# A change to a kernel

A Trainium2 kernel in raw Bass. Each change is traced through the code before it is run; then its result is given, and at the end why.

## The inputs

From the reference program:

~~~python
kernel_name = 'mk_decoder_postln_d1_seqx_r8_91e4fd'
~~~

The reference program's inputs, by name, type and shape:

~~~text
x: float32 [64, 64, 256]
ctx_2048: float32 [64, 64, 256]
L0_attn_W_Q: float32 [16, 256, 16]
L0_attn_W_K: float32 [16, 256, 16]
L0_attn_W_V: float32 [16, 256, 16]
L0_attn_W_G: float32 [256, 256]
L0_attn_W_O: float32 [256, 256]
L0_attn_gn_weight: float32 [256]
L0_attn_gn_bias: float32 [256]
L0_xattn_Wq: float32 [256, 256]
L0_xattn_Wk: float32 [64, 256]
L0_xattn_Wv: float32 [64, 256]
L0_xattn_Wfc: float32 [256, 256]
L0_xattn_bfc: float32 [256]
L0_ffn_w1: float32 [1024, 256]
L0_ffn_b1: float32 [1024]
L0_ffn_w2: float32 [256, 1024]
L0_ffn_b2: float32 [256]
~~~

## The kernel

This version passes the check below. Parts that the changes do not touch are left out, as marked.

~~~python
from contextlib import ExitStack
import numpy as np
import concourse.bass as bass
from concourse import mybir
from concourse.alu_op_type import AluOpType as ALU
F32 = mybir.dt.float32
F32R = mybir.dt.float32r
BF16 = mybir.dt.bfloat16
ACT = mybir.ActivationFunctionType
AX = mybir.AxisListType
SEQS, SEQ, D = 64, 64, 256
TOKENS = SEQS * SEQ
P = 128
KC = D // P
TB = 256
QK = 2 * KC * TB
TP = TB // P
BS = TB // SEQ
NB = TOKENS // TB
HEADS, HD = 16, 16
HC = HEADS // KC
SPLITS = ((0, 0), (0, 1), (1, 0), (0, 2), (2, 0), (1, 1))
SROWS = len(SPLITS) * HD
XHEADS, XG, XD = 32, 8, 8
XJ = XHEADS // XG
F = 1024
FC = F // P
EPS = 1e-5
ATTN_EPS = 1e-5
LAG_GATE, LAG_CROSS, LAG_FFN = 1, 2, 3
def shape_constants():
    f = np.float32
    half = HD // 2
    xscale = (np.arange(0, HD, 2, dtype=f) + f(0.4 * HD)) / f(1.4 * HD)
    pos = np.arange(SEQ, dtype=f)
    scale = xscale[None, :] ** (pos[:, None] / f(64))
    inv = f(1.0) / f(10000.0) ** (np.arange(half, dtype=f) / f(half))
    angle = pos[:, None] * inv[None, :]
    p = np.arange(P)
    pair = (p % HD) // 2
    sign = np.where(p % 2 == 0, f(-1), f(1))[:, None]
    xpos = np.stack([(np.cos(angle) * scale)[:, pair].T, (np.cos(angle) * (f(1) / scale))[:, pair].T,
                     sign * (np.sin(angle) * scale)[:, pair].T,
                     sign * (np.sin(angle) * (f(1) / scale))[:, pair].T], 1).astype(f)
    gammas = f(1) - np.exp(np.linspace(np.log(1.0 / 32), np.log(1.0 / 64), HEADS)).astype(f)
    b, t = p // SEQ, p % SEQ
    decay = np.zeros((P, HC, KC, P), f)
    lag = (t[None, :] - t[:, None])
    seen = (b[None, :] == b[:, None]) & (lag >= 0)
    for h in range(HC):
        for c in range(KC):
            decay[:, h, c] = np.where(seen, gammas[HC * c + h] ** np.maximum(lag, 0).astype(f), 0)
    small = np.zeros((P, XJ + HC), f)
    for j in range(XJ):
        small[:, j] = (p % 32) // XD == j
    mats = np.zeros((P, 3, P), f)
    mats[:, 0] = np.eye(P)
    for s in range(2):
        mats[:, 1 + s] = (b[:, None] == s) & (t[:, None] == t[None, :])
    ones = np.zeros((P, 2, 32), f)
    for jj in range(2):
        ones[:, jj] = np.arange(32)[None, :] // XD == 2 * jj + b[:, None]
    small[:, XJ:] = (p[:, None] // HD == np.arange(8)[None, :]) / HD
    spread = np.zeros((P, 4, P), f)
    for tc in range(4):
        for h in range(8):
            spread[8 * tc + h, tc] = p // HD == h
    return {"c_spread": spread.reshape(P, -1), "c_xpos": xpos, "c_decay": decay.reshape(P, -1), "c_small": small,
            "c_mats": mats.reshape(P, -1), "c_ones": ones.reshape(P, -1)}
def build(nc, x, ctx, wq, wk, wv, wg, wo, gnw, gnb, xwq, xwk, xwv, xwfc, xbfc, w1, b1, w2, b2,
# ... lines 71 to 74 left out
    scratch = nc.dram_tensor("qk_scratch", (NB, P, 3 * 2 * KC * TB), BF16, kind="Internal").ap()
    qk_blocks = scratch
    qk_heads = scratch.rearrange("n (h d) (a f) -> n d h a f", d=HD, f=KC * TB)
    stack = ExitStack()
    with stack:
        def sb(name, shape, dt=F32):
            return stack.enter_context(nc.sbuf_tensor(name, shape, dt))
        def ps(name, shape, dt=F32):
            return stack.enter_context(nc.psum_tensor(name, shape, dt))
        def sem(name):
            return stack.enter_context(nc.semaphore(name))
        NW = 6
# ... lines 87 to 118 left out
        qk_part = sb("qk_part", [P, 3, 2, KC, TB], BF16)
        qk_st = sb("qk_st", [SROWS, HC, 2, KC, TB], BF16)
        v_par = sb("v_par", [P, 2, TP, D])
        rT = sb("rT", [P, HC, KC, P])
# ... lines 123 to 126 left out
        y_rstd = sb("y_rstd", [P, TP * KC * 8])
        y_rstdT = sb("y_rstdT", [TP * KC * 8, P])
        y_norm = sb("y_norm", [P, KC, TB])
        y_sq = y_norm
        carrier = sb("carrier", [P, 16])
        minus_half = sb("minus_half", [P, TP * KC * 8])
        zT = sb("zT", [P, KC, TB])
        bn6 = sb("bn6", [P, 3, TP, 6])
        bn2 = sb("bn2", [P, 3, TP, 2])
        rstd = sb("rstd", [P, 3, TP])
        x1 = sb("x1", [P, TP, D])
        x1_b = sb("x1_b", [P, TP, D])
        x2 = sb("x2", [P, TP, D])
        x2_b = sb("x2_b", [P, TP, D])
        y_out = sb("y_out", [P, TP, D])
        qx = sb("qx", [P, KC, TB])
        kx = sb("kx", [P, KC, BS, XJ, SEQ])
        vx = sb("vx", [P, TP, XG * XD])
        vx_bd = sb("vx_bd", [P, 2 * TP, XG, 2, 32])
        e_sb = sb("e_sb", [P, XHEADS, SEQ])
        e_max = sb("e_max", [P, XHEADS])
        pT = sb("pT", [P, 4, KC, 2, P])
        oT = sb("oT", [P, TP, KC, P])
        h_sb = sb("h_sb", [P, 2, 2, TB])
        h_hi, h_lo = sb("h_hi", [P, FC, TB], F32R), sb("h_lo", [P, FC, TB], F32R)
        raw = rT[:, :, :, :].rearrange("p h c s -> p (h c s)")\
            .rearrange("p (w k n) -> p w k n", w=4, k=KC)
        raw_xq = ctx_in[:, :, :]
        raw_kv = y_sb[:, :, :].rearrange("p a b -> p (a b)")[:, 0:2 * KC * XG * XD]\
            .rearrange("p (w k n) -> p w k n", w=2, k=KC)
        w1_raw = e_sb[:, :, :].rearrange("p a b -> p (a b)")
        w2_raw = pT[:, :, :, :, :].rearrange("p a b c d -> p (a b c d)")
        bank = [ps(f"bank{k}", [P, 2, 256]) for k in range(4)]
        big = ps("big", [P, 4, 2, 256])
        names = """w_in wf_in c_in late_in bias_in w_split w_quant1 w_quant2 w_abs w_abs_all w_thr w_zero
            w_ge w_acc w_mean x_load c_load x_store qk_swapped qk_stored qk_stacked
            xT cT x1T x2T q xq var k s0a s0b v g rt rx o1 f0 f1 f2 f3 t0a t0b kx_ps vx_ps s1a s1b pv0 f_out t1a t1b
            r0 pv1 vd o2 r1 av0 av
            q_ev k_ev qk_hi qk_mid qk_cos qk_sin qk_sum qk_rem qk_lo
            xTh cTh x1Th x2Th sqd qx_sb v_sb th e0a e0b e1a e1b h0 h1 h2 h3 p0a p1a vx_sb vbd y_ev
            xTl cTl x1Tl x2Tl yn rt_sb veps m0a m0b m1a m1b d0a d0b d1a d1b z gp a1 st1 ag1 x1d
            p0b p1b kx_sb rd0 rd1 o0d o1d a3 st3 ag3 y3d rm0 rm1 a2 st2 ag2 x2d
            gmove x1b x2b ypow ep1 ep2 ep3 po1 po2 po3 yaff hh0 hh1 hh2 hh3 hs0 hs1 hs2 hs3 xres""".split()
        S = {n: sem(n) for n in names}
        block = stack.enter_context(nc.Block())
        def done(eng, name, i, lag=0):
            n = i - lag
            if isinstance(n, int):
                n = min(n, NB - 1)
                if n < 0:
                    return
            eng.wait_ge(S[name], n + 1)
        def freed(eng, i, *users):
            for name, lag in users:
                n = i - lag
                if not isinstance(n, int) or 0 <= n < NB:
                    eng.wait_ge(S[name], n + 1)
                    return
        def iterations(eng, one):
            def act(i):
                return [0 <= i - lag < NB for lag in range(4)]
            for i in range(LAG_FFN + 1):
                one(i, act(i))
            with eng.Fori(0, NB - (LAG_FFN + 1)) as j:
                one(j + (LAG_FFN + 1), [True] * 4)
            for i in range(NB, NB + LAG_FFN):
                one(i, act(i))
        ident = mats[:, 0, :]
        @block.sync
        def _(eng):
            for k, w in enumerate((wq, wk, wv, wg)):
                eng.dma_start(raw[:, k, :, :], w.rearrange("(k p) n -> p k n", p=P)).then_inc(S["w_in"], 16)
            eng.dma_start(raw_xq, xwq.rearrange("(k p) n -> p k n", p=P)).then_inc(S["w_in"], 16)
            for k, w in enumerate((xwk, xwv)):
                eng.dma_start(raw_kv[:, k, :, :], w.rearrange("(k p) n -> p k n", p=P)).then_inc(S["w_in"], 16)
            def partners(src, par):
                return src[par:P:2, :, :, :]
            def one(i, on):
                ret, gate, cross, ffn = on
                if ret:
                    done(eng, "xT", i, 1)
                    eng.dma_start(x_in[:, :, :], x_blocks[i, :, :, :]).then_inc(S["x_load"], 16)
                if isinstance(i, int) and i == 0:
                    for w_raw, w, k in ((w1_raw, w1, KC), (w2_raw, w2, FC)):
                        eng.dma_start(w_raw.rearrange("p (k n) -> p k n", k=k),
                                      w.rearrange("(k p) n -> p k n", p=P)).then_inc(S["wf_in"], 16)
                if gate:
                    n = i - LAG_GATE
                    if isinstance(n, int) and n == 0:
                        eng.wait_ge(S["w_split"], 1)
                    done(eng, "a1", n, 1)
                    eng.dma_start(x_res[:, :, :], x_blocks[n, :, :, :]).then_inc(S["xres"], 16)
                    done(eng, "cT", n, 1)
                    eng.dma_start(ctx_in[:, :, :], ctx_blocks[n, :, :, :]).then_inc(S["c_load"], 16)
                if ret:
                    done(eng, "k_ev", i)
                    done(eng, "q_ev", i)
                    done(eng, "qk_lo", i, 1)
                    for par in range(2):
                        eng.dma_start(partners(qk_swap, par), partners(qk, 1 - par))\
                           .then_inc(S["qk_swapped"], 16)
                    for step, first, last in (("qk_mid", 0, 2), ("qk_lo", 2, 3)):
                        done(eng, step, i)
                        eng.dma_start(qk_blocks[i, :, first * QK:last * QK],
                                      qk_part[:, first:last, :, :, :].rearrange("p a w k t -> p (a w k t)"))\
                           .then_inc(S["qk_stored"], 16)
                        if step == "qk_mid":
                            done(eng, "r1", i, 1)
                        eng.wait_ge(S["qk_stored"], 16 * (2 * i + (1 if first == 0 else 2)))
                        for n, parts in enumerate(SPLITS):
                            if (2 in parts) == (step == "qk_lo"):
                                rows = qk_st[n * HD:(n + 1) * HD, :, :, :, :].rearrange("d h w k t -> d h w (k t)")
                                for w in range(2):
                                    eng.dma_start(rows[:, :, w, :], qk_heads[i, :, :, 2 * parts[w] + w, :])\
                                       .then_inc(S["qk_stacked"], 16)
            iterations(eng, one)
        @block.tensor
        def _(eng):
            def transposes(src, k, step):
                for c in range(KC):
                    for t in range(TP):
                        mm = eng.transpose(bank[k][:, c, t * P:(t + 1) * P],
                                           src[:, t, c * P:(c + 1) * P], ident)
                mm.then_inc(S[step], 1)
            def split_product(o, parts, last, step=None):
                for n, (w, a) in enumerate(parts):
                    mm = eng.matmul(o, w, a, start=(n == 0), stop=(n == len(parts) - 1))
                if last:
                    mm.then_inc(S[step], 1)
            def project(w, hi, lo, k, step):
                for oc in range(KC):
                    cols = slice(oc * P, (oc + 1) * P)
                    parts = [(a[:, w, kc, cols], b[:, kc, :])
                             for a, b in ((w_lo, hi), (w_hi, lo), (w_hi, hi)) for kc in range(KC)]
                    split_product(bank[k][:, oc, :], parts, oc == KC - 1, step)
            def out_rows(act, w, k, step):
                for t in range(TP):
                    for kc in range(KC):
                        mm = eng.matmul(bank[k][:, t, :], act(t, kc), w[:, kc, :],
                                        start=(kc == 0), stop=(kc == KC - 1))
                mm.then_inc(S[step], 1)
            def hidden_out(t, f, step):
                n = 0
                for fc in range(FC):
                    if t == 0 and fc % 2 == 0:
                        done(eng, f"hs{fc // 2}", f)
                    for a in (h_lo, h_hi):
                        mm = eng.matmul(bank[1][:, t, :], a[:, fc, t * P:(t + 1) * P], w2q[:, fc, :],
                                        start=(n == 0), stop=(n == 2 * FC - 1))
                        n += 1
                if step:
                    mm.then_inc(S[step], 1)
            def ret_scores(t, step):
                scores = big[:, :, :, :].rearrange("p a b c -> p (a b c)")
                for h in range(HC):
                    for c in range(KC):
                        toks = slice(t * P, (t + 1) * P)
                        mm = eng.matmul(scores[:, (h * KC + c) * P:(h * KC + c + 1) * P],
                                        qk_st[:, h, 1, c, toks], qk_st[:, h, 0, c, toks],
                                        start=True, stop=True)
                mm.then_inc(S[step], 1)
            def ret_values(t, step):
                for c in range(KC):
                    for par in range(2):
                        for r in range(4):
                            mm = eng.matmul(bank[1][32 * r:32 * r + 32, c, t * P:(t + 1) * P],
                                            v_par[:, par, t, c * P + 32 * r:c * P + 32 * r + 32],
                                            rT[:, 2 * r + par, c, :],
                                            start=(par == 0), stop=(par == 1),
                                            tile_position=(0, 32 * r))
                mm.then_inc(S[step], 1)
            def cross_scores(t, half, step):
                for r in (2 * half, 2 * half + 1):
                    for c in range(KC):
                        rows = slice(32 * r, 32 * r + 32)
                        for b in range(2):
                            tok = (2 * t + b) * SEQ
                            mm = eng.matmul(big[b * SEQ:(b + 1) * SEQ, r, c, :], qx[rows, c, tok:tok + SEQ],
                                            kx[rows, c, 2 * t + b, :, :].rearrange("p j s -> p (j s)"),
                                            start=True, stop=True)
                mm.then_inc(S[step], 1)
            def rstd_spread(g):
                done(eng, "rt_sb", g)
                for t in range(TP):
                    for c in range(KC):
                        mm = eng.matmul(bank[3][:, c, t * P:(t + 1) * P], spread[:, t * KC + c, :],
                                        y_rstdT[:, :], start=True, stop=True)
                mm.then_inc(S["rx"], 1)
            def prob_transposes(half, step):
                for r in (2 * half, 2 * half + 1):
                    for q in range(4):
                        mm = eng.transpose(big[:, r, :, :].rearrange("p a b -> p (a b)")[:, q * P:(q + 1) * P],
                                           e_sb[:, :, :].rearrange("p h s -> p (h s)")
                                           [:, (4 * r + q) * P:(4 * r + q + 1) * P], ident)
                mm.then_inc(S[step], 1)
            def prob_values(t, k, step):
                for c in range(KC):
                    for b in range(2):
# ... lines 325 to 330 left out
                    for jj in range(2):
                        for r in range(4):
                            mm = eng.matmul(bank[k][32 * r:32 * r + 32, 1, c * P:(c + 1) * P],
                                            ones[:, jj, :], pT[:, r, c, jj, :],
                                            start=(jj == 0), stop=(jj == 1), tile_position=(0, 32 * r))
                mm.then_inc(S[step], 1)
            eng.wait_ge(S["c_in"], 16 * 3)
            def one(i, on):
                ret, gate, cross, ffn = on
                g, b, f = i - LAG_GATE, i - LAG_CROSS, i - LAG_FFN
                def feed_forward(u, k):
                    for oc in range(2):
                        fc = 2 * u + oc
                        parts = [(w1q[:, kc, fc * P:(fc + 1) * P], a[:, kc, :])
                                 for a in (x2T_lo, x2T_hi) for kc in range(KC)]
                        split_product(bank[k][:, oc, :], parts, oc == 1, f"f{u}")
                if isinstance(i, int) and i == 1:
                    eng.wait_ge(S["late_in"], 16 * 8)
                    eng.wait_ge(S["w_zero"], 3)
                    eng.wait_ge(S["w_abs"], 2)
                    done(eng, "v_sb", 0)
                    eng.matmul(bank[0][:, 0, 0:2], all_mean[:, :], abs_sum[:, :], start=True, stop=True)\
                       .then_inc(S["w_abs_all"], 1)
                    eng.wait_ge(S["w_thr"], 1)
                if ret:
                    eng.wait_ge(S["x_load"], 16 * i + 16)
                    freed(eng, i, ("a1", 2), ("xTl", 1))
                    transposes(x_in, 2, "xT")
                if gate:
                    done(eng, "rm0", g)
                    ret_scores(1, "r1")
                if gate:
                    freed(eng, g, ("a3", 3), ("gp", 0))
                    ret_values(0, "av0")
                if cross:
                    done(eng, "vx_sb", b)
                    done(eng, "kx_sb", b)
                    for s in range(2):
                        mm = eng.matmul(bank[3][:, 1, s * P:(s + 1) * P], mats[:, 1 + s, :],
                                        vx[:, :, :].rearrange("p t c -> p (t c)"), start=True, stop=True)
                    mm.then_inc(S["vd"], 1)
                if ffn:
# ... lines 373 to 377 left out
                if ret:
                    done(eng, "xTl", i)
                    if isinstance(i, int) and i == 0:
                        eng.wait_ge(S["w_split"], 1)
                    freed(eng, i, ("vbd", 2), ("q_ev", 1))
# ... lines 383 to 390 left out
                if gate:
                    eng.wait_ge(S["c_load"], 16 * g + 16)
                    done(eng, "y_ev", g)
                    transposes(ctx_in, 1, "cT")
                if gate:
                    done(eng, "sqd", g)
                    freed(eng, i, ("q_ev", 0), ("vbd", 2))
                    for t in range(TP):
                        for c in range(KC):
                            mm = eng.matmul(bank[3][:, 0, (t * KC + c) * 8:(t * KC + c + 1) * 8],
                                            y_sq[:, c, t * P:(t + 1) * P], small[:, XJ:],
                                            start=True, stop=True)
                    mm.then_inc(S["var"], 1)
                if ffn:
# ... lines 405 to 418 left out
                if ret:
                    freed(eng, i, ("x2Tl", 3), ("k_ev", 0))
                    for t in range(TP):
                        parts = [(a[:, kc, t * P:(t + 1) * P], w[:, 2, kc, :])
                                 for a, w in ((xT_lo, w_hi), (xT_hi, w_lo), (xT_hi, w_hi))
                                 for kc in range(KC)]
                        split_product(bank[0][:, t, :], parts, t == TP - 1, "v")
                if gate:
                    done(eng, "ypow", g)
# ... lines 428 to 432 left out
                if ffn:
                    if isinstance(f, int) and f == 0:
                        eng.wait_ge(S["w_quant2"], 1)
                    done(eng, "x2Tl", f)
# ... lines 437 to 459 left out
                if cross:
                    done(eng, "p0b", b)
                    cross_scores(1, 1, "s1b")
                if ffn:
                    freed(eng, i, ("gp", 0), ("cTl", 1), ("a3", 4))
                    feed_forward(3, 1)
                if gate:
                    freed(eng, i, ("h2", 3), ("qx_sb", 2), ("xTl", 0))
                    for t in range(TP):
                        parts = [(a[:, kc, t * P:(t + 1) * P], w[:, kc, :])
                                 for a, w in ((cT_lo, wxv_hi), (cT_hi, wxv_lo), (cT_hi, wxv_hi))
                                 for kc in range(KC)]
                        split_product(bank[2][:, 0, t * 64:(t + 1) * 64], parts, t == TP - 1, "vx_ps")
                if ffn:
                    freed(eng, i, ("h3", 3))
                    hidden_out(0, f, None)
                if cross:
                    done(eng, "p0a", b)
                    done(eng, "p0b", b)
                    freed(eng, i, ("h1", 3), ("v_sb", 0), ("o1d", 3))
                    done(eng, "vbd", b)
                    prob_values(0, 0, "pv0")
                if ffn:
                    hidden_out(1, f, "f_out")
                if cross:
                    done(eng, "e1a", b)
                    prob_transposes(0, "t1a")
                if cross:
                    done(eng, "e1b", b)
                    prob_transposes(1, "t1b")
                if gate:
                    done(eng, "z", g)
                    done(eng, "vx_sb", g)
                    out_rows(lambda t, kc: zT[:, kc, t * P:(t + 1) * P], wo_sb, 2, "o1")
                if ret:
                    eng.wait_ge(S["qk_stacked"], 16 * 2 * len(SPLITS) * (i + 1))
                    freed(eng, i, ("p1b", 2), ("rm1", 1))
                    if not (isinstance(i, int) and not cross):
                        done(eng, "p1a", b)
                    ret_scores(0, "r0")
                if cross:
                    done(eng, "p1a", b)
                    done(eng, "p1b", b)
                    done(eng, "o0d", b)
                    prob_values(1, 0, "pv1")
            iterations(eng, one)
        @block.scalar
        def _(eng):
            def copy(o, a):
                return eng.activation(o, a, ACT.Copy)
            eng.dma_start(mats[:, :, :].rearrange("p a b -> p (a b)"), c_mats).then_inc(S["c_in"], 16)
            eng.dma_start(small[:, :], c_small).then_inc(S["c_in"], 16)
            eng.dma_start(xpos[:, :, :].rearrange("p a b -> p (a b)"),
                          c_xpos.rearrange("p a b -> p (a b)")).then_inc(S["c_in"], 16)
            eng.dma_start(decay[:, :], c_decay).then_inc(S["late_in"], 16)
            eng.dma_start(spread[:, :, :].rearrange("p a b -> p (a b)"), c_spread[0:32, :])\
               .then_inc(S["late_in"], 16)
            eng.dma_start(ones[:, :, :].rearrange("p a b -> p (a b)"), c_ones).then_inc(S["late_in"], 16)
            eng.dma_start(wo_sb[:, :, :], wo.rearrange("(k p) n -> p k n", p=P)).then_inc(S["late_in"], 16)
            eng.dma_start(wfc_sb[:, :, :], xwfc.rearrange("(k p) n -> p k n", p=P)).then_inc(S["late_in"], 16)
            eng.dma_start(b1_sb[:, :], b1).then_inc(S["late_in"], 16)
            eng.dma_start(gn_w[:, :], gnw).then_inc(S["late_in"], 16)
            eng.dma_start(gn_b[:, :], gnb).then_inc(S["late_in"], 16)
            def one(i, on):
                ret, gate, cross, ffn = on
                g, b, f = i - LAG_GATE, i - LAG_CROSS, i - LAG_FFN
                def gelu(u, k):
                    done(eng, f"f{u}", f)
                    if u < 2:
                        done(eng, f"hs{u + 2}", f, 1)
                    else:
                        done(eng, f"hs{u - 2}", f)
                    for oc in range(2):
# ... lines 533 to 539 left out
                def exponent(t, half):
                    ab = "ab"[half]
                    done(eng, f"d{t}{ab}", b)
                    rows = e_sb[:, half * XHEADS // 2:(half + 1) * XHEADS // 2, :]
                    eng.activation(rows, rows, ACT.Exp, scale=float(XD) ** -0.5).then_inc(S[f"e{t}{ab}"], 1)
                if ret:
                    done(eng, "xT", i)
# ... lines 547 to 549 left out
                if cross:
                    done(eng, "vd", b)
                    done(eng, "pv1", b, 1)
                    for h in range(2):
                        rows = slice(h * SEQ, (h + 1) * SEQ)
                        src = bank[3][rows, 1, :].rearrange("p (a d) -> p a d", d=XD)
                        for jj in range(2):
                            mm = copy(vx_bd[rows, :, :, jj, (2 * jj + h) * XD:(2 * jj + h + 1) * XD]
                                      .rearrange("p a b d -> p (a b) d"), src)
                    mm.then_inc(S["vbd"], 1)
# ... lines 560 to 573 left out
                    done(eng, "x1T", b)
                    done(eng, "xq", b, 1)
                    copy(x1T_hi[:, :, :], bank[2][:, :, :]).then_inc(S["x1Th"], 1)
                if gate:
                    done(eng, "cT", g)
                    done(eng, "vx_ps", g, 1)
                    copy(cT_hi[:, :, :], bank[1][:, :, :]).then_inc(S["cTh"], 1)
                if ffn:
                    done(eng, "x2T", f)
                    done(eng, "f3", f, 1)
                    copy(x2T_hi[:, :, :], bank[0][:, :, :]).then_inc(S["x2Th"], 1)
                if cross:
                    done(eng, "xq", b)
                    done(eng, "s1b", b, 1)
                    copy(qx[:, :, :], bank[2][:, :, :]).then_inc(S["qx_sb"], 1)
                if ret:
                    done(eng, "g", i)
                    done(eng, "gmove", i, 1)
                    eng.activation(gate_th[:, :, :], bank[1][:, :, :], ACT.Tanh, scale=0.5)\
                       .then_inc(S["th"], 1)
                if cross:
                    exponent(0, 0)
                if ret:
                    done(eng, "v", i)
                    done(eng, "av", i, 1)
                    if isinstance(i, int) and i == 0:
                        eng.wait_ge(S["w_zero"], 3)
                    for par in range(2):
                        cols = [t_[:, :, :].rearrange("p t (h c) -> p (t h) c", c=2 * HD)[:, :, par * HD:par * HD + HD]
                                for t_ in (v_par[:, par, :, :], bank[0][:, :, :])]
                        mm = copy(cols[0], cols[1])
                    mm.then_inc(S["v_sb"], 1)
                if ret:
                    done(eng, "qk_sum", i)
                    if not (isinstance(i, int) and i == 0):
                        eng.wait_ge(S["qk_stored"], 32 * i)
                    copy(qk_part[:, 0, :, :, :], qk[:, :, :, :]).then_inc(S["qk_hi"], 1)
                if cross:
                    exponent(0, 1)
                if ret:
                    done(eng, "qk_rem", i)
                    copy(qk_part[:, 1, :, :, :], qk_swap[:, :, :, :]).then_inc(S["qk_mid"], 1)
                if cross:
                    done(eng, "t0a", b)
                    done(eng, "pv1", b, 1)
                    copy(pT[:, 0:2, :, :, :].rearrange("p r a b c -> p (r a b c)"),
                         big[:, 0:2, :, :].rearrange("p r a b -> p (r a b)")).then_inc(S["p0a"], 1)
                if ffn:
                    if isinstance(f, int) and f == 0:
                        eng.wait_ge(S["late_in"], 16 * 8)
                    gelu(0, 2)
                if ffn:
                    gelu(1, 0)
                    gelu(2, 2)
                    gelu(3, 1)
                if gate:
                    done(eng, "vx_ps", g)
                    done(eng, "vd", g, 1)
                    copy(vx[:, :, :].rearrange("p t c -> p (t c)"), bank[2][:, 0, 0:P]).then_inc(S["vx_sb"], 1)
                    done(eng, "kx_ps", g)
                    done(eng, "s1b", g, 1)
                    for j in range(XJ):
                        mm = eng.activation(kx[:, :, :, j, :], bank[3][:, :, :].rearrange("p c (s t) -> p c s t", t=SEQ),
                                            ACT.Copy, scale=small[:, j:j + 1])
                    mm.then_inc(S["kx_sb"], 1)
                if cross:
                    exponent(1, 0)
                if cross:
                    exponent(1, 1)
                if cross:
                    done(eng, "t1a", b)
# ... lines 645 to 655 left out
                if ffn:
                    done(eng, "y3d", f)
                    eng.dma_start(out_blocks[f, :, :, :], y_out[:, :, :]).then_inc(S["x_store"], 16)
            iterations(eng, one)
            eng.wait_ge(S["x_store"], 16 * NB)
        @block.vector
        def _(eng):
            def bcast(ap, axis, n):
                a = ap.unsqueeze(axis)
                shape = list(a.shape)
                shape[axis] = n
                return a.to_broadcast(shape)
            eng.wait_ge(S["w_in"], 16 * 7)
            v_heads = raw[:, 2, :, :].rearrange("p k (h d) -> p (k h) d", d=HD)
            eng.tensor_reduce(v_mean[:, :], v_heads, AX.X, ALU.add).then_inc(S["w_mean"], 1)
            eng.wait_ge(S["w_mean"], 1)
            eng.tensor_scalar(v_mean[:, :], v_mean[:, :], 1.0 / HD, None, ALU.mult).then_inc(S["w_mean"], 1)
            eng.wait_ge(S["w_mean"], 2)
            eng.tensor_tensor(v_heads, v_heads, bcast(v_mean[:, :], 2, HD), ALU.subtract).then_inc(S["w_mean"], 1)
            eng.wait_ge(S["w_mean"], 3)
            sources = [raw[:, k, :, :] for k in range(4)] + [raw_xq]
            for k, src in enumerate(sources):
                eng.tensor_copy(w_hi[:, k, :, :], src).then_inc(S["w_acc"], 1)
            kx_rep = bcast(raw_kv[:, 0, :, :].rearrange("p k (g d) -> p (k g) d", d=XD), 2, XJ)
            kx_hi = w_hi[:, 5, :, :].rearrange("p k (g j d) -> p (k g) j d", j=XJ, d=XD)
            kx_lo = w_lo[:, 5, :, :].rearrange("p k (g j d) -> p (k g) j d", j=XJ, d=XD)
            eng.tensor_copy(kx_hi, kx_rep).then_inc(S["w_acc"], 1)
            eng.tensor_copy(wxv_hi[:, :, :], raw_kv[:, 1, :, :]).then_inc(S["w_acc"], 1)
            eng.wait_ge(S["w_acc"], 7)
            for k, src in enumerate(sources):
                eng.tensor_tensor(w_lo[:, k, :, :], src, w_hi[:, k, :, :], ALU.subtract)
# ... lines 687 to 689 left out
            def weight_sums():
                eng.wait_ge(S["wf_in"], 16 * 2)
                for k, r_ in enumerate((w1_raw, w2_raw)):
                    eng.tensor_reduce(abs_sum[:, k:k + 1], r_, AX.X, ALU.add, apply_absolute_value=True)\
                       .then_inc(S["w_abs"], 1)
            def thresholds():
                eng.wait_ge(S["w_abs_all"], 1)
                eng.tensor_scalar(thr[:, 0, :], bank[0][:, 0, 0:2], 0.7, None, ALU.mult).then_inc(S["w_thr"], 1)
                eng.wait_ge(S["w_thr"], 1)
                eng.tensor_scalar(thr[:, 1, :], thr[:, 0, :], -1.0, None, ALU.mult).then_inc(S["w_thr"], 1)
            def ternary():
                eng.wait_ge(S["w_thr"], 2)
                for k, (r_, q_, s_) in enumerate((
                        (w1_raw, w1q[:, :, :].rearrange("p a b -> p (a b)"), "w_quant1"),
                        (w2_raw, w2q[:, :, :].rearrange("p a b -> p (a b)"), "w_quant2"))):
                    eng.tensor_scalar(q_, r_, thr[:, 1, k:k + 1], None, ALU.is_le).then_inc(S["w_ge"], 1)
                    eng.wait_ge(S["w_ge"], k + 1)
                    eng.scalar_tensor_tensor(out=q_, in0=r_, scalar=thr[:, 0, k:k + 1], in1=q_,
                                             op0=ALU.is_ge, op1=ALU.subtract).then_inc(S[s_], 1)
            def low_part(o, k, hi, step):
                eng.tensor_tensor(o[:, :, :], bank[k][:, :, :], hi[:, :, :], ALU.subtract).then_inc(S[step], 1)
            def times_tables(a, first, step):
                for w in range(2):
                    rows = a[:, w, :, :].rearrange("p k (s t) -> p (k s) t", t=SEQ)
                    mm = eng.tensor_tensor(rows, rows, bcast(xpos[:, first + w, :], 1, KC * BS), ALU.mult)
                mm.then_inc(S[step], 1)
            def norm_sum(k, psum_bank, residual, y):
                eng.tensor_tensor(y[:, :, :], psum_bank[:, :, :], residual[:, :, :], ALU.add)\
                   .then_inc(S[f"a{k}"], 1)
            def norm_stats(k, y, n):
                done(eng, f"a{k}", n)
                for t in range(TP):
                    mm = eng.bn_stats(bn6[:, k - 1, t, :], y[:, t, :])
                mm.then_inc(S[f"st{k}"], 1)
                done(eng, f"st{k}", n)
                eng.memset(carrier[:, k:k + 1], 0.0)
                for t in range(TP):
                    mm = eng.bn_aggr(bn2[:, k - 1, t, :], bn6[:, k - 1, t, :])
                mm.then_inc(S[f"ag{k}"], 1)
            def norm_apply(k, y, n, y_done):
                done(eng, f"po{k}", n)
                for t in range(TP):
                    mm = eng.tensor_scalar(y[:, t, :], y[:, t, :], bn2[:, k - 1, t, 0:1],
                                           rstd[:, k - 1, t:t + 1], ALU.subtract, ALU.mult)
                mm.then_inc(S[y_done], 1)
            def softmax_shift(t, b, half):
                ab = "ab"[half]
                heads = slice(half * XHEADS // 2, (half + 1) * XHEADS // 2)
                done(eng, f"s{t}{ab}", b)
                rows = big[:, 2 * half:2 * half + 2, :, :].rearrange("p r c (j s) -> p (r c j) s", s=SEQ)
                eng.tensor_reduce(e_max[:, heads], rows, AX.X, ALU.max).then_inc(S[f"m{t}{ab}"], 1)
                done(eng, f"m{t}{ab}", b)
                if t == 0:
                    done(eng, f"t1{ab}", b, 1)
                else:
                    done(eng, f"t0{ab}", b)
                eng.tensor_tensor(e_sb[:, heads, :], rows, bcast(e_max[:, heads], 2, SEQ), ALU.subtract)\
                   .then_inc(S[f"d{t}{ab}"], 1)
            def probs_out(b):
                done(eng, "t0b", b)
                done(eng, "pv1", b, 1)
                eng.tensor_copy(pT[:, 2:4, :, :, :].rearrange("p r a b c -> p (r a b c)"),
                                big[:, 2:4, :, :].rearrange("p r a b -> p (r a b)")).then_inc(S["p0b"], 1)
            def normalize(t, b):
                done(eng, f"pv{t}", b)
                den = bank[0][:, 1, :].rearrange("p (c s) -> p c s", c=KC)
                num = bank[0][:, 0, :].rearrange("p (c s) -> p c s", c=KC)
                done(eng, "o2", b, 1)
                eng.reciprocal(oT[:, t, :, :], den).then_inc(S[f"rd{t}"], 1)
                done(eng, f"rd{t}", b)
                eng.tensor_tensor(oT[:, t, :, :], num, oT[:, t, :, :], ALU.mult).then_inc(S[f"o{t}d"], 1)
            def decayed(t, i):
                done(eng, f"r{t}", i)
                if t == 0:
                    done(eng, "av", i, 1)
                else:
                    done(eng, "av0", i)
                eng.tensor_tensor(rT[:, :, :, :].rearrange("p h c s -> p (h c s)"),
                                  big[:, :, :, :].rearrange("p r c s -> p (r c s)"), decay[:, :],
                                  ALU.mult).then_inc(S[f"rm{t}"], 1)
            def one(i, on):
                ret, gate, cross, ffn = on
                g, b, f = i - LAG_GATE, i - LAG_CROSS, i - LAG_FFN
                if isinstance(i, int) and i == 1:
                    thresholds()
                if ffn:
# ... lines 776 to 814 left out
                if ret:
                    if isinstance(i, int) and i == 0:
                        eng.wait_ge(S["c_in"], 16 * 3)
                    eng.wait_ge(S["qk_swapped"], 32 * i + 32)
                    times_tables(qk, 0, "qk_cos")
                    times_tables(qk_swap, 2, "qk_sin")
# ... lines 821 to 855 left out
                if ffn:
                    done(eng, "f_out", f)
                    done(eng, "x2b", f)
                    if not (isinstance(f, int) and f == 0):
                        eng.wait_ge(S["x_store"], 16 * f)
                    norm_sum(3, bank[1], x2_b, y_out)
                if ffn:
# ... lines 863 to 865 left out
                if gate:
# ... lines 867 to 870 left out
                    norm_sum(1, bank[2], x_res, x1)
                if isinstance(i, int) and i == 1:
                    ternary()
                if isinstance(i, int) and i == 0:
                    weight_sums()
                if ret:
                    if isinstance(i, int) and i == 0:
                        eng.wait_ge(S["late_in"], 16 * 8)
                    decayed(0, i)
            iterations(eng, one)
        @block.gpsimd
        def _(eng):
# ... lines 883 to 889 left out
            def carry(place):
                eng.tensor_tensor(carrier[:, place:place + 1], minus_half[:, 0:1], minus_half[:, 0:1], ALU.add)
            def power(k, n):
                done(eng, f"ag{k}", n)
                done(eng, {1: "x1d", 2: "x2d", 3: "y3d"}[k], n, 1)
                carry(3 + k)
                eng.tensor_scalar(rstd[:, k - 1, :], bn2[:, k - 1, :, 1], EPS, None, ALU.add)\
                   .then_inc(S[f"ep{k}"], 1)
                done(eng, f"ep{k}", n)
                eng.tensor_tensor(rstd[:, k - 1, :], rstd[:, k - 1, :], minus_half[:, 0:TP], ALU.pow)\
                   .then_inc(S[f"po{k}"], 1)
            eng.wait_ge(S["w_zero"], 4)
            eng.wait_ge(S["bias_in"], 32)
            def one(i, on):
                ret, gate, cross, ffn = on
                g, b, f = i - LAG_GATE, i - LAG_CROSS, i - LAG_FFN
                if isinstance(i, int) and i == 1:
                    eng.wait_ge(S["late_in"], 16 * 8)
                if cross:
# ... lines 909 to 914 left out
                    eng.tensor_tensor(y_rstd[:, :], y_var[:, :], minus_half[:, :], ALU.pow)\
                       .then_inc(S["ypow"], 1)
                if cross:
                    done(eng, "x1d", b)
                    done(eng, "a2", b, 1)
                    for t in range(TP):
                        mm = eng.tensor_tensor(x1_b[:, t, :], x1[:, t, :], bfc_sb[:, :], ALU.add)
                    mm.then_inc(S["x1b"], 1)
                if ffn:
                    done(eng, "x2d", f)
                    done(eng, "a3", f, 1)
                    for t in range(TP):
                        mm = eng.tensor_tensor(x2_b[:, t, :], x2[:, t, :], b2_sb[:, :], ALU.add)
                    mm.then_inc(S["x2b"], 1)
                if gate:
                    done(eng, "yn", g)
                    carry(8)
                    for kc in range(KC):
                        mm = eng.tensor_scalar(y_norm[:, kc, :], y_norm[:, kc, :], gn_w[:, kc:kc + 1],
                                               gn_b[:, kc:kc + 1], ALU.mult, ALU.add)
                    mm.then_inc(S["yaff"], 1)
                if gate:
                    done(eng, "yaff", g)
                    done(eng, "gmove", g)
                    done(eng, "o1", g, 1)
                    eng.tensor_tensor(zT[:, :, :], gate_sb[:, :, :], y_norm[:, :, :], ALU.mult)\
                       .then_inc(S["z"], 1)
                def gelu_low(u):
                    part = slice(2 * u, 2 * u + 2)
                    done(eng, f"hh{u}", f)
                    done(eng, "f_out", f, 1)
                    eng.tensor_tensor(h_lo[:, part, :], h_sb[:, u % 2, :, :], h_hi[:, part, :], ALU.subtract)\
                       .then_inc(S[f"hs{u}"], 1)
                if ret:
                    done(eng, "qk_mid", i)
                    eng.tensor_tensor(qk_part[:, 2, :, :, :], qk_swap[:, :, :, :], qk_part[:, 1, :, :, :],
                                      ALU.subtract).then_inc(S["qk_lo"], 1)
                if ffn:
                    gelu_low(0)
                if ffn:
                    gelu_low(1)
                    gelu_low(2)
                    gelu_low(3)
                if ffn:
                    power(3, f)
            iterations(eng, one)
_CONSTS = ("c_xpos", "c_decay", "c_small", "c_mats", "c_ones", "c_spread")
def kernel(x, ctx_2048, L0_attn_W_Q, L0_attn_W_K, L0_attn_W_V, L0_attn_W_G, L0_attn_W_O,
           L0_attn_gn_weight, L0_attn_gn_bias, L0_xattn_Wq, L0_xattn_Wk, L0_xattn_Wv, L0_xattn_Wfc,
           L0_xattn_bfc, L0_ffn_w1, L0_ffn_b1, L0_ffn_w2, L0_ffn_b2):
    import numpy as _np
    import concourse.bacc as _bacc
    from concourse import mybir as _mybir
    from concourse.bass_utils import run_bass_kernel_spmd as _run
    def heads(w):
        return _np.asarray(w).transpose(1, 0, 2).reshape(D, D)
    def columns(v):
        return _np.asarray(v).reshape(-1, P).T
    laid = {
        "x": _np.asarray(x).reshape(TOKENS, D), "ctx": _np.asarray(ctx_2048).reshape(TOKENS, D),
        "wq": heads(L0_attn_W_Q), "wk": heads(L0_attn_W_K), "wv": heads(L0_attn_W_V),
        "wg": _np.asarray(L0_attn_W_G), "wo": _np.asarray(L0_attn_W_O),
        "gnw": columns(L0_attn_gn_weight), "gnb": columns(L0_attn_gn_bias),
        "xwq": _np.asarray(L0_xattn_Wq).T, "xwk": _np.asarray(L0_xattn_Wk).T,
        "xwv": _np.asarray(L0_xattn_Wv).T, "xwfc": _np.asarray(L0_xattn_Wfc).T,
        "xbfc": _np.asarray(L0_xattn_bfc),
        "w1": _np.asarray(L0_ffn_w1).T, "b1": columns(L0_ffn_b1),
        "w2": _np.asarray(L0_ffn_w2).T, "b2": _np.asarray(L0_ffn_b2),
    }
    tables = shape_constants()
    laid.update({name: tables[name] for name in _CONSTS})
    nc = _bacc.Bacc("TRN2", target_bir_lowering=False, num_devices=1)
    arrays, args = {}, []
    for name, a in laid.items():
        a = _np.ascontiguousarray(a)
        arrays[f"in_{name}"] = a
        args.append(nc.dram_tensor(f"in_{name}", a.shape, _mybir.dt.from_np(a.dtype), kind="ExternalInput").ap())
    args.append(nc.dram_tensor("out_0", (TOKENS, D), F32, kind="ExternalOutput").ap())
# ... lines 993 to 996 left out
~~~

## The check

Each version is built for the chip and then run in the instruction-level simulator with its race detector on. The run must end, and the outputs must be finite and agree with the reference within bounds. A version can fail by a data race, a semaphore race, a deadlock, NaN or inf, wrong values, a read of memory that it has not written, or a refusal by the build. The simulator fills memory that was never written with NaN and refuses most reads of bytes that still belong to an earlier tile.

## Change 1, to the kernel above

~~~diff
--- before.py
+++ after.py
@@ -21,6 +21,7 @@
 HC = HEADS // KC
 SPLITS = ((0, 0), (0, 1), (1, 0), (0, 2), (2, 0), (1, 1))
 SROWS = len(SPLITS) * HD
+STACKS = sum(1 if a == b else 2 for a, b in SPLITS)
 XHEADS, XG, XD = 32, 8, 8
 XJ = XHEADS // XG
 F = 1024
@@ -159,7 +160,7 @@
         bank = [ps(f"bank{k}", [P, 2, 256]) for k in range(4)]
         big = ps("big", [P, 4, 2, 256])
         names = """w_in wf_in c_in late_in bias_in w_split w_quant1 w_quant2 w_abs w_abs_all w_thr w_zero
-            w_ge w_acc w_mean x_load c_load x_store qk_swapped qk_stored qk_stacked
+            w_ge w_acc w_mean x_load c_load x_store qk_swapped qk_stored qk_low_stored qk_stacked
             xT cT x1T x2T q xq var k s0a s0b v g rt rx o1 f0 f1 f2 f3 t0a t0b kx_ps vx_ps s1a s1b pv0 f_out t1a t1b
             r0 pv1 vd o2 r1 av0 av
             q_ev k_ev qk_hi qk_mid qk_cos qk_sin qk_sum qk_rem qk_lo
@@ -225,20 +226,27 @@
                     for par in range(2):
                         eng.dma_start(partners(qk_swap, par), partners(qk, 1 - par))\
                            .then_inc(S["qk_swapped"], 16)
-                    for step, first, last in (("qk_mid", 0, 2), ("qk_lo", 2, 3)):
+                    for step, stored, first, last in (("qk_mid", "qk_stored", 0, 2),
+                                                      ("qk_lo", "qk_low_stored", 2, 3)):
                         done(eng, step, i)
                         eng.dma_start(qk_blocks[i, :, first * QK:last * QK],
                                       qk_part[:, first:last, :, :, :].rearrange("p a w k t -> p (a w k t)"))\
-                           .then_inc(S["qk_stored"], 16)
-                        if step == "qk_mid":
-                            done(eng, "r1", i, 1)
-                        eng.wait_ge(S["qk_stored"], 16 * (2 * i + (1 if first == 0 else 2)))
+                           .then_inc(S[stored], 16)
+                    done(eng, "r1", i, 1)
+                    for low, stored in ((False, "qk_stored"), (True, "qk_low_stored")):
+                        eng.wait_ge(S[stored], 16 * i + 16)
                         for n, parts in enumerate(SPLITS):
-                            if (2 in parts) == (step == "qk_lo"):
-                                rows = qk_st[n * HD:(n + 1) * HD, :, :, :, :].rearrange("d h w k t -> d h w (k t)")
-                                for w in range(2):
-                                    eng.dma_start(rows[:, :, w, :], qk_heads[i, :, :, 2 * parts[w] + w, :])\
-                                       .then_inc(S["qk_stacked"], 16)
+                            if (2 in parts) != low:
+                                continue
+                            rows = qk_st[n * HD:(n + 1) * HD, :, :, :, :].rearrange("d h w k t -> d h w (k t)")
+                            if parts[0] == parts[1]:
+                                first = 2 * parts[0]
+                                eng.dma_start(rows, qk_heads[i, :, :, first:first + 2, :])\
+                                   .then_inc(S["qk_stacked"], 16)
+                                continue
+                            for w in range(2):
+                                eng.dma_start(rows[:, :, w, :], qk_heads[i, :, :, 2 * parts[w] + w, :])\
+                                   .then_inc(S["qk_stacked"], 16)
             iterations(eng, one)
         @block.tensor
         def _(eng):
@@ -492,7 +500,7 @@
                     done(eng, "vx_sb", g)
                     out_rows(lambda t, kc: zT[:, kc, t * P:(t + 1) * P], wo_sb, 2, "o1")
                 if ret:
-                    eng.wait_ge(S["qk_stacked"], 16 * 2 * len(SPLITS) * (i + 1))
+                    eng.wait_ge(S["qk_stacked"], 16 * STACKS * (i + 1))
                     freed(eng, i, ("p1b", 2), ("rm1", 1))
                     if not (isinstance(i, int) and not cross):
                         done(eng, "p1a", b)
@@ -606,7 +614,7 @@
                 if ret:
                     done(eng, "qk_sum", i)
                     if not (isinstance(i, int) and i == 0):
-                        eng.wait_ge(S["qk_stored"], 32 * i)
+                        eng.wait_ge(S["qk_stored"], 16 * i)
                     copy(qk_part[:, 0, :, :, :], qk[:, :, :, :]).then_inc(S["qk_hi"], 1)
                 if cross:
                     exponent(0, 1)
@@ -947,6 +955,8 @@
                        .then_inc(S[f"hs{u}"], 1)
                 if ret:
                     done(eng, "qk_mid", i)
+                    if not (isinstance(i, int) and i == 0):
+                        eng.wait_ge(S["qk_low_stored"], 16 * i)
                     eng.tensor_tensor(qk_part[:, 2, :, :, :], qk_swap[:, :, :, :], qk_part[:, 1, :, :, :],
                                       ALU.subtract).then_inc(S["qk_lo"], 1)
                 if ffn:
~~~

### Trace

1. The diff, hunk by hunk.
 - `STACKS = sum(1 if a == b else 2 ...)` is a new constant.
 - The semaphore `qk_low_stored` is added to `names`.
 - Sync now issues both stores (parts 0–1 on `qk_stored`, part 2 on `qk_low_stored`), then waits `r1`, then stacks. Pairs with equal parts become one DMA into `qk_st`.
 - Tensor's wait before `r0` becomes `16 * STACKS * (i + 1)`.
 - Scalar's wait before `qk_hi` becomes `qk_stored >= 16 * i`.
 - GpSimd gains `qk_low_stored >= 16 * i` before it writes `qk_part[:, 2]`.

2. Count of stack DMAs. `SPLITS` has (0,0) and (1,1) as equal pairs, giving 1 each, and four mixed pairs giving 2 each, so `STACKS` = 10. The loop for low=False issues (0,0):1, (0,1):2, (1,0):2, (1,1):1 = 6. For low=True it issues (0,2):2, (2,0):2 = 4. The total is 10 DMAs, +160 per trip. Tensor waits 160 at i=0, 320 at i=1, 2560 at i=15. The count is exact.

3. Can the `qk_stacked` wait be met by increments of a later trip? Trip i+1 stacks only after `done(eng, "r1", i + 1, 1)`, that is `r1` of block i. Tensor issues `ret_scores(1, "r1")` for block i in its trip i+1, after its `r0` wait for block i in trip i. Hence no increment of trip i+1 exists while that wait is pending. All ten increments of trip i are needed to reach the value, which suits the Trainium skill's DMA page, where only the full count means that the data has landed.

4. Do the merged DMAs move the right bytes? `qk_heads` is [n, 16, 8, 6, 512], with f = KC*TB = 512. The source `[i, :, :, first:first + 2, :]` is [16, 8, 2, 512]; `rows` is [16, 8, 2, 512]. The old pair read a = 2*parts[w]+w: for (0,0) that is 0 and 1, for (1,1) 2 and 3. `first` is 0 and 2, giving the same slices in the same w order. As access patterns, the source's last two dims are contiguous (1024 elements) and the destination is contiguous across h, w and t in each partition. It reduces to three dims, as few as the old single-w copies had. Dim 0 of the SBUF side carries the partitions, 16 rows from n*16. The reuse of the name `first` follows the end of the store loop, and the next call resets it.

5. DRAM order. Stacks of parts 0 and 1 follow `qk_stored >= 16 * i + 16`; one store per trip makes this 16 at i=0, 32 at i=1, 256 at i=15. The low group also follows `qk_low_stored >= 16 * i + 16`. Pair (0,2) reads a=0 and a=5, (2,0) reads a=4 and a=1; columns 4 and 5 are part 2, columns 0 to 3 come from the first store. Each trip has its own block i. Since sync waits each store out before the next trip, two stores never share a semaphore in flight.

6. Reuse of `qk_part[:, 0]` and `[:, 1]`. The scalar wait fell from 32*i, which covered both stores, to 16*i. The stores of parts 0–1 for trips 0..i-1 give exactly 16*i, and store i cannot start before `qk_mid` of i. So the DMA reads of these two parts are finished before the overwrite.

7. The old scalar wait also implied that GpSimd had finished `qk_lo` of i-1, which reads `qk_part[:, 1]` and `qk_swap`. Is that lost? Scalar overwrites part 1 in trip i after `done(eng, "qk_sum", i)` and `qk_rem`. Sync issues the swap of trip i only after `done(eng, "qk_lo", i, 1)`; Vector waits `qk_swapped >= 32 * i + 32` before `times_tables`, the step before `qk_sum`. The exact body of `qk_sum` and `qk_rem` is left out, but Vector is strict FIFO in issue and scalar waits for `qk_sum` i. The chain qk_lo(i-1) → swap(i) → Vector → scalar still orders that read before the write. Vector's own read of part 0 in `qk_rem` of i-1 was already waited for by scalar before `qk_mid` of i-1.

8. Reuse of `qk_part[:, 2]`. GpSimd writes it in trip i; the reader is the low store of i-1. The added wait is skipped at i=0, needs 16 at i=1 and 240 at i=15. Sync has issued exactly i low stores by then, because the next needs this very `qk_lo`. `eng.wait_ge(S["qk_low_stored"], 16 * i)` closes it.

9. `qk_st` reuse. Readers of the old block are `r0` and `r1` of i-1. `done(eng, "r1", i, 1)` sits before both stack groups; matmuls finish in program order, so `r1` covers `r0` too.

10. Deadlock. Sync now waits for `qk_lo` of i before any stack of i. Could `qk_lo` need a part stacking? `qk_stacked` is waited for in the printed code only at `r0`, for the full count, which already required the low stacks and thus `qk_lo`. The new edge therefore closes no new cycle. GpSimd's new wait needs the low store of i-1, which sync issues ahead of its `r1` wait in trip i-1 and which depends on `qk_lo` of i-1 only, already past on GpSimd. At i=0, `done` with n=-1 returns. The epilogue trips have ret False, so none of this code is issued.

11. Semaphores. The printed names number 12+9+29+7+9+21+21+17+20 = 145, now 146, against 256 in hardware; how many the builder reserves is not shown. No SBUF or PSUM is added. In trips of `Fori`, the waits are linear in i, like the existing ones.

12. Weighing. The riskiest new access is the scalar overwrite of `qk_part[:, 1]` against GpSimd's read in the previous `qk_lo`, now that the scalar wait no longer covers the low store. The line that closes it is sync's `done(eng, "qk_lo", i, 1)` before the swap. The part 2 overwrite is closed by the added GpSimd wait. No fault was found; a pass is forecast, with the residual risk in left-out lines and in the builder's handling of the 4-dim copy.

Verdict before the run: it passes the check (chance of passing: 91 in 100).

### Result

The version passed the check.

## Why change 1 passed

A near version failed with a semaphore race:

~~~text
SemaphoreRace: SP (I-71) waits for semaphore $119 qk_stored >= 16, which can be met by SP (I-67) (incremented it to 16) and also by SP (I-69) (incremented it to 32): on hardware the wait may pass after either.
~~~

From that version to this one (the hunks that bear on the fault; 2 others are left out):

~~~diff
--- before.py
+++ after.py
@@ -160,5 +161,5 @@
         big = ps("big", [P, 4, 2, 256])
         names = """w_in wf_in c_in late_in bias_in w_split w_quant1 w_quant2 w_abs w_abs_all w_thr w_zero
-            w_ge w_acc w_mean x_load c_load x_store qk_swapped qk_stored qk_stacked
+            w_ge w_acc w_mean x_load c_load x_store qk_swapped qk_stored qk_low_stored qk_stacked
             xT cT x1T x2T q xq var k s0a s0b v g rt rx o1 f0 f1 f2 f3 t0a t0b kx_ps vx_ps s1a s1b pv0 f_out t1a t1b
             r0 pv1 vd o2 r1 av0 av
@@ -226,18 +227,25 @@
                         eng.dma_start(partners(qk_swap, par), partners(qk, 1 - par))\
                            .then_inc(S["qk_swapped"], 16)
-                    for step, first, last in (("qk_mid", 0, 2), ("qk_lo", 2, 3)):
+                    for step, stored, first, last in (("qk_mid", "qk_stored", 0, 2),
+                                                      ("qk_lo", "qk_low_stored", 2, 3)):
                         done(eng, step, i)
                         eng.dma_start(qk_blocks[i, :, first * QK:last * QK],
                                       qk_part[:, first:last, :, :, :].rearrange("p a w k t -> p (a w k t)"))\
-                           .then_inc(S["qk_stored"], 16)
+                           .then_inc(S[stored], 16)
                     done(eng, "r1", i, 1)
-                    for low in (False, True):
-                        eng.wait_ge(S["qk_stored"], 16 * (2 * i + 1 + low))
+                    for low, stored in ((False, "qk_stored"), (True, "qk_low_stored")):
+                        eng.wait_ge(S[stored], 16 * i + 16)
                         for n, parts in enumerate(SPLITS):
-                            if (2 in parts) == low:
-                                rows = qk_st[n * HD:(n + 1) * HD, :, :, :, :].rearrange("d h w k t -> d h w (k t)")
-                                for w in range(2):
-                                    eng.dma_start(rows[:, :, w, :], qk_heads[i, :, :, 2 * parts[w] + w, :])\
-                                       .then_inc(S["qk_stacked"], 16)
+                            if (2 in parts) != low:
+                                continue
+                            rows = qk_st[n * HD:(n + 1) * HD, :, :, :, :].rearrange("d h w k t -> d h w (k t)")
+                            if parts[0] == parts[1]:
+                                first = 2 * parts[0]
+                                eng.dma_start(rows, qk_heads[i, :, :, first:first + 2, :])\
+                                   .then_inc(S["qk_stacked"], 16)
+                                continue
+                            for w in range(2):
+                                eng.dma_start(rows[:, :, w, :], qk_heads[i, :, :, 2 * parts[w] + w, :])\
+                                   .then_inc(S["qk_stacked"], 16)
             iterations(eng, one)
         @block.tensor
@@ -607,5 +615,5 @@
                     done(eng, "qk_sum", i)
                     if not (isinstance(i, int) and i == 0):
-                        eng.wait_ge(S["qk_stored"], 32 * i)
+                        eng.wait_ge(S["qk_stored"], 16 * i)
                     copy(qk_part[:, 0, :, :, :], qk[:, :, :, :]).then_inc(S["qk_hi"], 1)
                 if cross:
@@ -948,4 +956,6 @@
                 if ret:
                     done(eng, "qk_mid", i)
+                    if not (isinstance(i, int) and i == 0):
+                        eng.wait_ge(S["qk_low_stored"], 16 * i)
                     eng.tensor_tensor(qk_part[:, 2, :, :, :], qk_swap[:, :, :, :], qk_part[:, 1, :, :, :],
                                       ALU.subtract).then_inc(S["qk_lo"], 1)
~~~

Both stores are now issued before any stacking, so the weak spot is sync's first wait. It must mean that parts 0 and 1 have landed in `qk_blocks[i]`, while the part 2 store may still be in flight.

In the near version both stores raised `qk_stored`, and `16 * (2 * i + 1 + low)` is 16 at i=0, low=False. The message names that pair: SP (I-67) increments to 16, SP (I-69) to 32, and I-71's wait for 16 can be met after either.

Here `S[stored]` sends the part 2 store to `qk_low_stored`, and each group waits for `16 * i + 16` on its own semaphore. Sync passes both waits before the next trip's stores, so one store per semaphore is in flight. The kernel before the change shared `qk_stored` safely, because it waited for 16 * (2i + 1) before issuing the second store.

The deciding rule is the checker's, from the message. The Trainium skill's DMA page agrees: two DMAs in flight on one semaphore can fill each other's count. A stale stack on a chip was not run.

The other users follow the split. Scalar waits `qk_stored` for `16 * i` before overwriting part 0. GpSimd waits `qk_low_stored` for `16 * i` before overwriting part 2.

The trace in hindsight. The forecast was right. Step 5 decided it: one store per semaphore per trip, each waited out, so "two stores never share a semaphore in flight". Steps 6 and 8 close the reuse of `qk_part` with 16*i on each semaphore. Recounted: 10 stack DMAs, 6 and 4, 160 per trip, 2560 at i=15, and 145 names, now 146.

Step 7 rests on left-out lines for `qk_sum` and `qk_rem`, as it partly says. Step 12 named the part 1 overwrite as riskiest, whereas the near run failed at the shared store semaphore. The pass settles, for the checker and the build, the doubts about the merged copy and the semaphore count.

To carry over. When two DMA stores that were separated by a wait are both issued ahead of it, check whether they raise the same semaphore: a wait for the first one's count needs its own semaphore, unless the second one's increment is ordered after the first one's, and every other wait on the old count must be recounted.
